# A change to a kernel

A Trainium2 kernel in raw Bass. Each change is traced through the code before it is run; then its result is given, and at the end why.

## The inputs

From the reference program:

~~~python
kernel_name = 'mk_recurrent_d1_jaxref_r4_6bab86'
~~~

The reference program's inputs, by name, type and shape:

~~~text
L0_attn_x: float32 [2, 2048, 256]
L0_attn_in_proj_w: float32 [1024, 256]
L0_attn_conv_w: float32 [512, 4]
L0_attn_conv_b: float32 [512]
L0_attn_x_proj_w: float32 [48, 512]
L0_attn_dt_proj_w: float32 [512, 16]
L0_attn_dt_proj_b: float32 [512]
L0_attn_A_log: float32 [512, 16]
L0_attn_D: float32 [512]
L0_attn_out_proj_w: float32 [256, 512]
L0_attn_mlp_w1: float32 [1024, 256]
L0_attn_mlp_w2: float32 [256, 1024]
L0_ffn_gate_w: float32 [256, 8]
L0_ffn_gate_b: float32 [8]
L0_ffn_w1: float32 [8, 256, 1024]
L0_ffn_b1: float32 [8, 1024]
L0_ffn_w2: float32 [8, 1024, 256]
L0_ffn_b2: float32 [8, 256]
~~~

## The kernel

This version passes the check below. Parts that the changes do not touch are left out, as marked.

~~~python
from contextlib import ExitStack
import concourse.bass as bass
from concourse import mybir
F32 = mybir.dt.float32
I32 = mybir.dt.int32
ALU = mybir.AluOpType
ACT = mybir.ActivationFunctionType
AX_X = mybir.AxisListType.X
P = 128
BATCH, SEQ, DM = 2, 2048, 256
DI = 2 * DM
NS = 16
RK = 16
XD = RK + 2 * NS
TAPS = 4
NE, HID = 8, 1024
BT = 512
NB = BATCH * SEQ // BT
NT = BT // P
AT = NB * NT
KC = DM // P
DC = DI // P
HC = HID // P
SLOTS = 256
TILES = (2 * BATCH * SEQ + NE * (SLOTS - 1)) // SLOTS
ZTILES = TILES + 1
LN_EPS = 1e-5
RMS_EPS = 1.1920929e-07
P_CONVW = 0
P_CONVB = P_CONVW + DC * TAPS
P_DTB = P_CONVB + DC
P_D = P_DTB + DC
P_ALOG = P_D + DC
P_GATE = P_ALOG + NS * DC
P_XPROJ = P_GATE + KC * NE
P_END = P_XPROJ + DC * XD
W1_COLS = KC * HID + HC
A_USES = ["TR0", "TR1", "IN0", "IN1", "IN2", "IN3", "XD", "CT", "DT0", "DT1", "DT2", "DT3"]
C_USES = (["YT%d" % c for c in range(DC)] + ["Z%d" % c for c in range(DC)] + ["OUT0", "OUT1", "T10", "T11"]
          + [w % q for q in range(2) for w in ("M1%d0", "M1%d1", "M1%d2", "M1%d3", "M2%d0", "M2%d1")])
M_USES = ["UP0", "UP1", "UP2", "UP3", "MT", "DN0", "DN1"]
PRE_AC = NB * KC
PRE_M = 4
PER_BODY = 6
FIRST_BODY = 1
assert PER_BODY * (NB - 1 - FIRST_BODY) < TILES <= PER_BODY * (NB - FIRST_BODY)
assert PRE_AC % 2 == 0 and len(A_USES) % 2 == 0 and len(C_USES) % 2 == 0 and PER_BODY * len(M_USES) % 2 == 0
A_WORK = (["LOADX", "XR", "TR0", "TR1", "HALO", "IN0", "IN1", "IN2", "CV0", "IN3", "SL0", "CV1", "SL1", "CV2",
           "SL2", "CV3", "SL3", "HKEEP", "XD", "BOUT", "CT", "DT0", "DT1", "DT2", "DT3", "SP", "DT", "DTU"])
C_WORK = (["LOADN"] + ["YT%d" % c for c in range(DC)] + ["Z%d" % c for c in range(DC)]
          + ["OUT0", "OUT1", "RMS", "NORM", "T10", "T11"]
          + [w % q for q in range(2) for w in ("M1%d0", "M1%d1", "M1%d2", "M1%d3", "M2%d0", "M2%d1")] + ["STORE"])
M_WORK = ["UP0", "UP1", "UP2", "UP3", "MT", "DN0", "DN1", "NEXT"]
def spread(work, first, last):
    slots = {}
    for i, w in enumerate(work):
        slots.setdefault(first + i * (last - first) // len(work), []).append(w)
    return slots
def schedule(with_c, with_a, tiles):
    n = NS * DC
    c = spread(C_WORK, 5, 42) if with_c else {}
    a = spread(A_WORK, 38, n - 1) if with_a else {}
    m = spread([(w, t) for t in range(tiles) for w in M_WORK], 0, n)
    order = []
    for s in range(NS):
        for k in range(DC):
            i = s * DC + k
            order.append(("S", "SCAN", (s, k)))
            order.append(("Y", "ADD", (s - 1, k)))
            order += [("M", w, t) for w, t in m.get(i, [])]
            order += [("C", w, None) for w in c.get(i, [])]
            order += [("A", w, None) for w in a.get(i, [])]
        order.append(("S", "KEEP", (s, None)))
    return order
def mamba_moe(nc, x, params, weights, w_dt, moe1, moe2, moe_b2, gate_b, mlp, out, b_rows, xn_rows, s_rows,
              slot_x, slot_y):
    with ExitStack() as ctx:
        def sb(name, shape, dtype=F32):
            return ctx.enter_context(nc.sbuf_tensor(name, shape, dtype))
        def sem(name):
            return ctx.enter_context(nc.semaphore(name))
        par = sb("par", [P, P_END])
        wts = sb("wts", [P, KC * 2 * DI + DC * DM])
        w_in = wts[:, 0:KC * 2 * DI].rearrange("p (k n) -> p k n", k=KC)
        w_out = wts[:, KC * 2 * DI:].rearrange("p (k n) -> p k n", k=DC)
        wdt = sb("wdt", [RK, DI])
        wm = sb("wm", [P, KC * HID + HC * DM])
        wm1 = wm[:, 0:KC * HID].rearrange("p (k n) -> p k n", k=KC)
        wm2 = wm[:, KC * HID:].rearrange("p (k n) -> p k n", k=HC)
        ident = sb("ident", [P, P])
        ones = sb("ones", [P, P])
        below = sb("below", [P, P])
        w1 = sb("w1", [P, W1_COLS])
        w1v = w1[:, 0:KC * HID].rearrange("p (k n) -> p k n", k=KC)
        w2 = sb("w2", [P, HC, DM])
        b2row = sb("b2row", [1, DM])
        xs = sb("xs", [P, 2, 2, DM])
        xsT = sb("xsT", [P, KC, SLOTS])
        ys = sb("ys", [P, 2, 2, DM])
        late = sb("late", [P, AT * DM])
        xn_all = late[:, :].rearrange("p (t d) -> p t d", t=AT)
        acc = late[:, 0:2 * NT * DI].rearrange("p (b t d) -> p b t d", b=2, t=NT)
        hid = late[:, 2 * NT * DI:2 * NT * DI + 2 * HC * SLOTS].rearrange("p (b k t) -> p b k t", b=2, k=HC)
        xa = sb("xa", [P, NT, DM])
        x1 = sb("x1", [P, NT, DM])
        xrT = sb("xrT", [P, 2, KC, BT])
        xpad = sb("xpad", [P, DC, TAPS - 1 + BT])
        x1T = xpad[:, 0:KC, 0:BT]
        xc = sb("xc", [P, 2, DC, BT])
        dt = sb("dt", [P, 2, DC, BT])
        dtu = sb("dtu", [P, 2, DC, BT])
        xdT = sb("xdT", [XD, BT])
        xdt = sb("xdt", [P, 2, NT, XD])
        th = sb("th", [P, 2, BT])
        halo = sb("halo", [P, 2, DC, TAPS - 1])
        carry = sb("carry", [P, 2, NS * DC])
        h = sb("h", [P, 2, DC, BT])
        bb = sb("bb", [P, 2, BT])
# ... lines 119 to 136 left out
        AE = AT * NE
# ... lines 138 to 141 left out
        EARLY, GATEB, RED, CNT, COUNTS, NTILE, ENDS, BASE, STEPS, TI, EF = 0, 64, 72, 104, 112, 240, 248, 256, 264, 280, 328
# ... lines 143 to 156 left out
        decay = ctx.enter_context(nc.psum_tensor("decay", [P, 2, BT], F32))
        hT = ctx.enter_context(nc.psum_tensor("hT", [P, 2, DI], F32))
        ac = ctx.enter_context(nc.psum_tensor("ac", [P, 2, 512], F32))
        mo = ctx.enter_context(nc.psum_tensor("mo", [P, 2, 512], F32))
# ... lines 161 to 194 left out
        dbu_ready = sem("dbu_ready")
        scanned = sem("scanned")
        carried = sem("carried")
        hT_ready = sem("hT_ready")
        y_added = sem("y_added")
        x1_in = sem("x1_in")
# ... lines 201 to 206 left out
        m_tanh = sem("m_tanh")
        s_out = sem("s_out")
        w1_in = sem("w1_in")
        w2_in = sem("w2_in")
        xs_in = [sem("xs_in0"), sem("xs_in1")]
        ys_out = [sem("ys_out0"), sem("ys_out1")]
        gathered = [sem("gathered0"), sem("gathered1")]
        sx_in = [sem("sx_in0"), sem("sx_in1")]
        d_scaled = sem("d_scaled")
        d_mixed = sem("d_mixed")
        d_gate = sem("d_gate")
        d_prod = sem("d_prod")
        d_ready = sem("d_ready")
        stored = [sem("stored0"), sem("stored1")]
        x_t = x.rearrange("(b h t p) d -> h b p t d", b=BATCH, t=NT, p=P)
        out_t = out.rearrange("(b h t p) d -> h b p t d", b=BATCH, t=NT, p=P)
        xn_t = xn_rows.rearrange("(m p t) d -> m p (t d)", p=P, t=NT)
        s_t = s_rows.rearrange("(m p t) d -> m p (t d)", p=P, t=NT)
        slot_x_t = slot_x.rearrange("(i p r) d -> i p (r d)", p=P, r=2)
        slot_y_t = slot_y.rearrange("(i p r) d -> i p (r d)", p=P, r=2)
        def flat3(ap):
            return ap.rearrange("p t d -> p (t d)")
        def before_a(m):
            if isinstance(m, int) and m == 0:
                return PRE_AC // 2
            return m * ((len(A_USES) + len(C_USES)) // 2) + (PRE_AC - len(C_USES)) // 2
        def before_c(m):
            last = isinstance(m, int) and m == NB - 1
            a_uses = NB * len(A_USES) // 2 if last else (m + 2) * (len(A_USES) // 2)
            return a_uses + m * (len(C_USES) // 2) + PRE_AC // 2
        def before_m(n):
            return (n - FIRST_BODY) * (PER_BODY * len(M_USES) // 2) + PRE_M // 2
        def full(eng, sems, before, u):
            eng.wait_ge(sems[u % 2], before + (u // 2 + 1))
        def free(eng, sems, before, u):
            eng.wait_ge(sems[u % 2], before + (u // 2 + 1))
        def read_out(eng, sems, before, u):
            eng.wait_ge(sems[u % 2], before + (u // 2 + 2))
        def apart(eng):
            eng.sem_inc(aside, 1)
        def walk(eng, do):
            def body(n, p, with_c, with_a, tiles):
                for kind, name, i in schedule(with_c, with_a, tiles):
                    if kind == "S":
                        do(kind, name, i, n, p)
                    elif kind == "Y" and i[0] >= 0:
                        do(kind, name, i, n, p)
                    elif kind == "Y" and with_c:
                        do(kind, name, (NS - 1, i[1]), n - 1, 1 - p)
                    elif kind == "C":
                        do(kind, name, i, n - 1, 1 - p)
                    elif kind == "A":
                        do(kind, name, i, n + 1, 1 - p)
                    elif kind == "M":
                        do(kind, name, i, n, p)
            for name in A_WORK:
                do("A", name, None, 0, 0)
            body(0, 0, False, True, 0)
            do("M", "START", None, 0, 0)
            with eng.Fori(0, (NB - 2) // 2) as i:
                body(i * 2 + 1, 1, True, True, PER_BODY)
                body(i * 2 + 2, 0, True, True, PER_BODY)
            body(NB - 1, 1, True, False, TILES - PER_BODY * (NB - 1 - FIRST_BODY))
            for k in range(DC):
                do("Y", "ADD", (NS - 1, k), NB - 1, 1)
            for name in C_WORK:
                do("C", name, None, NB - 1, 1)
        CONSTS = 14
        STATS = 2 * NB + 5
        AE = AT * NE
        neg_a = par[:, P_ALOG:P_ALOG + NS * DC]
        def x_dst(g):
            return xn_all[:, g * NT:(g + 1) * NT, :]
        def is_last_tile(m, i):
            return int(isinstance(m, int) and (m - FIRST_BODY) * PER_BODY + i == TILES - 1)
        def store(sp, g):
            sp.wait_ge(d_ready, g + 1)
            sp.dma_start(out_t[g // 2, g % 2], sx[:, g % 2, 0]).then_inc(stored[g % 2], 16)
        def finish(dve, g):
            b = g % 2
            dve.wait_ge(d_gate, g + 1)
            dve.wait_ge(sx_in[b], 32 * (g // 2 + 1))
            nc.vector.tensor_tensor(sx[:, b, 0], sx[:, b, 0], gy[:, b, 0], ALU.mult).then_inc(d_prod, 1)
            dve.wait_ge(d_prod, g + 1)
            nc.vector.tensor_tensor(sx[:, b, 0], sx[:, b, 0], sx[:, b, 1], ALU.add).then_inc(d_ready, 1)
        block = ctx.enter_context(nc.Block())
        @block.sync
        def _(sp):
# ... lines 295 to 311 left out
            def load_first(i):
                apart(sp)
                e = sp.value_load(eid[0:1, bass.ds(i, 1)], min_val=0, max_val=NE - 1)
                sp.dma_start(w1[:, :], moe1[bass.ds(e, 1)].rearrange("a p n -> p (a n)")).then_inc(w1_in, 16)
            def load_second(i):
                apart(sp)
                e = sp.value_load(eid[0:1, bass.ds(i, 1)], min_val=0, max_val=NE - 1)
                sp.dma_start(w2[:, :, :].rearrange("p k n -> p (k n)"),
                             moe2[bass.ds(e, 1)].rearrange("a p n -> p (a n)")).then_inc(w2_in, 16)
                sp.dma_start(b2row[:, :], moe_b2[bass.ds(e, 1)]).then_inc(w2_in, 16)
            def load_rows(i, slot):
                sp.dma_start(xs[:, slot, :, :].rearrange("p r d -> p (r d)"),
                             slot_x_t[bass.ds(i, 1)].rearrange("a p n -> p (a n)")).then_inc(xs_in[slot], 16)
            def load_b(m, s):
                sp.dma_start(bb[:, s % 2, :], b_rows[bass.ds(m * NS + s, 1), :].rearrange("a t -> (a t)")
                             .partition_broadcast(P)).then_inc(bb_in[s % 2], 16)
            def do(kind, name, i, m, p):
                if kind == "S" and name == "SCAN" and i[1] == 0:
                    s = i[0]
                    if s == 0:
                        sp.wait_ge(b_out, m * 16 + 16)
                        apart(sp)
                        if not (isinstance(m, int) and m == 0):
                            sp.wait_ge(dbu_ready, m * (NS * DC))
                        else:
                            sp.wait_ge(routed, 2)
                        load_b(m, 0)
                        load_b(m, 1)
                    elif s < NS - 1:
                        sp.wait_ge(dbu_ready, m * (NS * DC) + s * DC)
                        load_b(m, s + 1)
                elif kind == "A" and name == "LOADX":
                    if isinstance(m, int) and m == 1:
                        full(sp, ac_full, before_a(0), A_USES.index("TR1"))
                    elif not isinstance(m, int):
                        full(sp, ac_full, before_c(m - 2), C_USES.index("T11"))
                    sp.dma_start(flat3(xa[:, :, :]), xn_t[bass.ds(m, 1)].rearrange("a p n -> p (a n)")).then_inc(xa_in, 16)
                elif kind == "C" and name == "LOADN":
                    sp.wait_ge(s_out, m * 16 + 16)
                    if isinstance(m, int) is False or m == 0:
                        sp.wait_ge(routed, 2)
                    sp.dma_start(flat3(x1[:, :, :]), xn_t[bass.ds(m, 1)].rearrange("a p n -> p (a n)")).then_inc(x1_in, 16)
                elif kind == "C" and name == "STORE":
                    read_out(sp, ac_free, before_c(m), C_USES.index("M210"))
                    read_out(sp, ac_free, before_c(m), C_USES.index("M211"))
                    sp.dma_start(s_t[bass.ds(m, 1)].rearrange("a p n -> p (a n)"), flat3(x1[:, :, :])).then_inc(s_out, 16)
                elif kind == "M":
                    if name == "START":
                        sp.wait_ge(scattered, 16 * 2 * AT)
                        load_first(0)
                        load_rows(0, 0)
                        load_second(0)
                        load_rows(1, 1)
                        return
                    tile = (m - FIRST_BODY) * PER_BODY + i
                    last = isinstance(m, int) and tile == TILES - 1
                    if name == "MT" and not last:
                        read_out(sp, mo_free, before_m(m), i * len(M_USES) + M_USES.index("UP3"))
                        load_first(tile + 1)
                    elif name == "NEXT" and not last:
                        full(sp, mo_full, before_m(m), i * len(M_USES) + M_USES.index("DN1"))
                        load_second(tile + 1)
                        if not (isinstance(m, int) and tile == TILES - 2):
                            load_rows(tile + 2, i % 2)
            walk(sp, do)
            for g in range(NB):
                if g == 0:
                    sp.wait_ge(scanned, NB * NS * DC + 2)
                    sp.wait_ge(s_out, 16 + 16 * (NB - 1))
                if g == NB - 1:
# ... lines 382 to 393 left out
        def _(pool):
            def iota(dst, pattern, cm=0):
                nc.gpsimd.iota(dst, pattern, base=0, channel_multiplier=cm,
                               allow_small_or_imprecise_dtypes=True).then_inc(consts, 1)
# ... lines 398 to 416 left out
            def scatter(j):
                for k in range(2):
                    pool.indirect_dma_start(
                        out=slot_x, out_offset=bass.IndirectOffsetOnAxis(ap=slots[:, k, j:j + 1], axis=0),
                        in_=xn_all[:, j, :], in_offset=None).then_inc(scattered, 16)
            def do(kind, name, i, m, p):
                if kind == "S" and name == "SCAN":
                    s, c = i
                    first = isinstance(m, int) and m == 0
                    if first and s == 0 and c == 0:
                        pool.wait_ge(routed, 2)
                        pool.wait_ge(zero_out, 16 * (ZTILES * SLOTS * DM // (2048 * P)))
                        for j in range(AT):
                            scatter(j)
                    if s == 0 and c == 0:
                        pool.wait_ge(dtu_ready, m + 1)
                    if c == 0:
                        pool.wait_ge(bb_in[s % 2], m * (NS * 8) + (s // 2 * 16 + 16))
                    pool.wait_ge(scanned, m * (NS * DC) + (s * DC + c + 1))
                    nc.gpsimd.tensor_tensor(dbu[:, c % 2, :], dtu[:, p, c, :], bb[:, s % 2, :],
                                            ALU.mult).then_inc(dbu_ready, 1)
            walk(pool, do)
            for g in range(NB):
                if g == 0:
                    pool.wait_ge(scanned, NB * NS * DC + 2)
                    for b in range(2):
                        pool.wait_ge(ys_out[b], 16 * ((TILES + 1 - b) // 2) + 16)
                if g >= 2:
                    pool.wait_ge(d_prod, g - 1)
                for t in range(NT):
                    for k in range(2):
                        pool.indirect_dma_start(
                            out=gy[:, g % 2, k, t, :], out_offset=None, in_=slot_y,
                            in_offset=bass.IndirectOffsetOnAxis(ap=slots[:, k, g * NT + t:g * NT + t + 1], axis=0)
                        ).then_inc(gathered[g % 2], 16)
        @block.scalar
        def _(act):
# ... lines 454 to 465 left out
            nc.scalar.activation(lg, lg, ACT.Exp).then_inc(router_exp, 1)
            def do(kind, name, i, m, p):
                if kind == "S" and name == "SCAN":
                    s, c = i
                    if s == 0 and c == 0:
                        act.wait_ge(dt_ready, m + 1)
                        act.wait_ge(neg_a_ready, 2)
                    act.wait_ge(scanned, m * (NS * DC) + (s * DC + c + 1))
                    nc.scalar.activation(decay[:, c % 2, :], dt[:, p, c, :], ACT.Exp,
                                         scale=par[:, P_ALOG + s * DC + c:P_ALOG + s * DC + c + 1]).then_inc(decay_ready, 1)
                elif kind == "A":
# ... lines 477 to 491 left out
                    elif name == "XD":
                        u = A_USES.index(name)
                        if not (isinstance(m, int) and m == 0):
                            act.wait_ge(b_out, m * 16)
                        full(act, ac_full, b, u)
                        nc.scalar.copy(xdT[:, :], ac[0:XD, u % 2, :]).then_inc(ac_free[u % 2], 1)
                    elif name == "BOUT":
                        read_out(act, ac_free, b, A_USES.index("XD"))
                        act.dma_start(b_rows[bass.ds(m * NS, NS), :], xdT[RK:RK + NS, :]).then_inc(b_out, 16)
                    elif name[:2] == "DT" and len(name) == 3 and name[2] != "U":
                        c = int(name[2])
                        u = A_USES.index(name)
# ... lines 504 to 526 left out
                    elif name[:2] == "M1":
                        u = C_USES.index(name)
                        full(act, ac_full, b, u)
                        nc.scalar.activation(th[:, u % 2, :], ac[:, u % 2, :], ACT.Tanh, scale=0.5).then_inc(m_tanh, 1)
                elif kind == "M":
                    if name == "START":
                        for r in range(2):
                            full(act, mo_full, 0, 2 + r)
                            nc.scalar.copy(xsT[:, :, r:SLOTS:2], mo[:, r, 0:KC * P].rearrange("p (k t) -> p k t", k=KC)
                                           ).then_inc(mo_free[r], 1)
                        return
                    b = before_m(m)
                    if name[:2] == "UP":
                        pair = int(name[2])
                        u = i * len(M_USES) + M_USES.index(name)
                        full(act, mo_full, b, u)
                        for j in range(2):
                            hc = 2 * pair + j
                            last = nc.scalar.activation(hid[:, 0, hc, :], mo[:, u % 2, j * SLOTS:(j + 1) * SLOTS],
                                                        ACT.Relu, bias=w1[:, KC * HID + hc:KC * HID + hc + 1])
                        last.then_inc(mo_free[u % 2], 1)
                    elif name == "MT":
                        u = i * len(M_USES) + M_USES.index(name)
                        if is_last_tile(m, i):
                            return
                        full(act, mo_full, b, u)
                        nc.scalar.copy(xsT[:, :, :].rearrange("p k (t r) -> p k r t", r=2),
                                       mo[:, u % 2, :].rearrange("p (k r t) -> p k r t", k=KC, r=2)).then_inc(mo_free[u % 2], 1)
                    elif name[:2] == "DN":
                        r = int(name[2])
                        u = i * len(M_USES) + M_USES.index(name) - is_last_tile(m, i)
                        if r == 0:
                            act.wait_ge(ys_out[i % 2], (m - FIRST_BODY) * (16 * PER_BODY // 2) + (i // 2 * 16 + 16))
                        full(act, mo_full, b, u)
                        nc.scalar.copy(ys[:, i % 2, r, :], mo[:, u % 2, 0:DM]).then_inc(mo_free[u % 2], 1)
                        if r == 1:
                            tile = (m - FIRST_BODY) * PER_BODY + i
                            read_out(act, mo_free, b, u)
                            act.dma_start(slot_y_t[bass.ds(tile, 1)].rearrange("a p n -> p (a n)"),
                                          ys[:, i % 2, :, :].rearrange("p r d -> p (r d)")).then_inc(ys_out[i % 2], 16)
            walk(act, do)
            for g in range(NB):
                act.wait_ge(gathered[g % 2], 16 * 2 * NT * (g // 2 + 1))
                for t in range(NT):
                    j = g * NT + t
                    last = nc.scalar.mul(gy[:, g % 2, 0, t, :], gy[:, g % 2, 0, t, :], gates[:, 0, j:j + 1])
                last.then_inc(d_scaled, 1)
                act.wait_ge(d_mixed, g + 1)
                nc.scalar.activation(gy[:, g % 2, 0], gy[:, g % 2, 0], ACT.Silu).then_inc(d_gate, 1)
        @block.tensor
        def _(pe):
            pe.wait_ge(params_in, 64)
            pe.wait_ge(consts, CONSTS)
            for g in range(NB):
                pe.wait_ge(xn_ready, g * NT + NT)
                for k in range(KC):
                    u = g * KC + k
                    free(pe, ac_free, 0, u)
                    for j in range(NT):
                        last = pe.transpose(ac[:, u % 2, j * P:j * P + P], xn_all[:, g * NT + j, k * P:k * P + P], ident[:, :])
                    last.then_inc(ac_full[u % 2], 1)
                for k in range(KC):
                    read_out(pe, ac_free, 0, g * KC + k)
                for j in range(NT):
                    t = g * NT + j
                    for k in range(KC):
                        last = pe.matmul(mo[:, 0, t * NE:t * NE + NE], xrT[:, g % 2, k, j * P:j * P + P],
                                         par[:, P_GATE + k * NE:P_GATE + k * NE + NE], start=(k == 0), stop=(k == KC - 1))
            last.then_inc(mo_full[0], 1)
            pe.wait_ge(router, 12)
            pe.matmul(mo[:, 1, 0:AE], below[:, :], sel, start=True, stop=True)
            pe.matmul(mo[:, 1, AE:2 * AE], ones[:, :], sel, start=True, stop=True).then_inc(mo_full[1], 1)
            def products(dst, lhs, rhs, n):
                for k in range(n):
                    last = pe.matmul(dst, lhs(k), rhs(k), start=(k == 0), stop=(k == n - 1))
                return last
            def transposes(dst, pieces):
                for j, src in enumerate(pieces):
                    last = pe.transpose(dst[:, j * P:j * P + P], src, ident[:, :])
                return last
            def do(kind, name, i, m, p):
                if kind == "Y":
                    s, j = i
                    if j == 0:
                        pe.wait_ge(scanned, m * (NS * DC) + (s * DC + DC + 2))
                    pe.wait_ge(y_added, m * (NS * NT) + (s * NT + j + 1))
                    transposes(hT[:, j % 2, :], [h[:, s % 2, c, j * P:j * P + P] for c in range(DC)]).then_inc(hT_ready, 1)
                elif kind == "A" and name in A_USES:
                    u = A_USES.index(name)
                    b = before_a(m)
# ... lines 617 to 635 left out
                    elif name == "CT":
                        read_out(pe, ac_free, b, A_USES.index("XD"))
                        free(pe, ac_free, b, u)
                        apart(pe)
                        for j in range(NT):
                            last = pe.transpose(dst[:, j * XD:j * XD + XD], xdT[:, j * P:j * P + P], ident[0:XD, 0:XD])
                    else:
                        c = int(name[2])
                        free(pe, ac_free, b, u)
                        last = pe.matmul(dst, wdt[:, c * P:c * P + P], xdT[0:RK, :], start=True, stop=True)
                    last.then_inc(ac_full[u % 2], 1)
                elif kind == "C" and name in C_USES:
                    u = C_USES.index(name)
                    b = before_c(m)
                    dst = ac[:, u % 2, :]
                    if name[:2] == "YT":
                        c = int(name[2])
                        if c == 0:
                            pe.wait_ge(y_added, m * (NS * NT) + (NS * NT + 2))
                        free(pe, ac_free, b, u)
                        last = transposes(dst, [acc[:, p, j, c * P:c * P + P] for j in range(NT)])
# ... lines 657 to 675 left out
                    elif name[:2] == "M1":
                        q, pair = int(name[2]), int(name[3])
                        if q == 0 and pair == 0:
                            pe.wait_ge(wm_in, 16)
                            read_out(pe, ac_free, b, C_USES.index("T10"))
                            read_out(pe, ac_free, b, C_USES.index("T11"))
                        free(pe, ac_free, b, u)
                        for r in range(2):
                            hc = 2 * pair + r
                            last = products(dst[:, r * 256:r * 256 + 256], lambda k: wm1[:, k, hc * P:hc * P + P],
                                            lambda k: x1T[:, k, q * 256:q * 256 + 256], KC)
                    else:
                        q, r = int(name[2]), int(name[3])
                        if r == 0:
# ... lines 690 to 694 left out
                elif kind == "M":
# ... lines 696 to 707 left out
                    if name[:2] == "UP":
                        pair = int(name[2])
                        if pair == 0:
                            if i == 0:
                                read_out(pe, mo_free, b, -1)
                                read_out(pe, mo_free, b, -2)
                            else:
                                read_out(pe, mo_free, b, (i - 1) * len(M_USES) + M_USES.index("MT"))
                            pe.wait_ge(w1_in, tile * 16 + 16)
# ... lines 717 to 721 left out
                    elif name == "MT":
# ... lines 723 to 727 left out
                        last = transposes(mo[:, u % 2, :], [xs[:, (i + 1) % 2, r, k * P:k * P + P]
                                                            for k in range(KC) for r in range(2)])
                    else:
                        r = int(name[2])
                        if r == 0:
# ... lines 733 to 742 left out
                    last.then_inc(mo_full[u % 2], 1)
            walk(pe, do)
        @block.vector
        def _(dve):
# ... lines 747 to 750 left out
            dve.wait_ge(consts, CONSTS)
            nc.vector.tensor_scalar(par[:, P_CONVW:P_DTB], par[:, P_CONVW:P_DTB], 0.5, None, ALU.mult).then_inc(halved, 1)
            for g in range(NB):
                dve.wait_ge(x_in[g], 16)
# ... lines 755 to 762 left out
            dve.wait_ge(stats, n)
            nc.vector.tensor_scalar(ms[:, :], mv[:, :, 1], LN_EPS, None, ALU.add).then_inc(stats, 1)
            dve.wait_ge(stats, n + 1)
            nc.vector.reciprocal(roots[:, 0, :], ms[:, :]).then_inc(stats, 1)
            dve.wait_ge(stats, n + 2)
            nc.vector.tensor_tensor(ms[:, :], mv[:, :, 1], roots[:, 0, :], ALU.mult).then_inc(stats, 1)
            dve.wait_ge(stats, n + 3)
            nc.vector.tensor_scalar(ms[:, :], ms[:, :], RMS_EPS, None, ALU.add).then_inc(stats, 1)
            dve.wait_ge(stats, n + 4)
            nc.vector.reciprocal(roots[:, 1, :], ms[:, :]).then_inc(stats, 1)
# ... lines 773 to 777 left out
            def step(ins):
                done[0] += 1
                ins.then_inc(router, 1)
                dve.wait_ge(router, done[0])
            def by_te(a):
                return a.rearrange("p (t e) -> p t e", e=NE)
            def over_e(a, n=AT):
                return a.rearrange("p (t a) -> p t a", a=1).broadcast_to([P, n, NE])
            def over_t(a, n=AT):
                return a.rearrange("p (a e) -> p a e", a=1).broadcast_to([P, n, NE])
# ... lines 788 to 806 left out
            step(nc.vector.tensor_reduce(rank, cmp.rearrange("p (t f) -> p t f", f=NE), AX_X, ALU.add))
            nc.vector.tensor_scalar(m0, rank, 0.0, None, ALU.is_equal)
            nc.vector.tensor_scalar(m1, rank, 1.0, None, ALU.is_equal)
            step(nc.vector.tensor_scalar(sel, rank, 1.5, None, ALU.is_lt))
            step(nc.vector.tensor_tensor(rank, m0, prob, ALU.mult))
            step(nc.vector.tensor_reduce(gates[:, 0, :], by_te(rank), AX_X, ALU.add))
            step(nc.vector.tensor_tensor(rank, m1, prob, ALU.mult))
            step(nc.vector.tensor_reduce(gates[:, 1, :], by_te(rank), AX_X, ALU.add))
            full(dve, mo_full, 0, 1)
            step(nc.vector.tensor_copy(tot.rearrange("p (e t) -> p e t", e=NE),
                                       mo[:, 1, AE:2 * AE].rearrange("p (t e) -> p e t", e=NE)))
            step(nc.vector.tensor_tensor_scan(incl, seg, tot, 0.0, ALU.mult, ALU.add))
            counts = incl.rearrange("p (e t) -> p e t", e=NE)[:, :, AT - 1:AT].broadcast_to([P, NE, 16])
            c3 = cnt.rearrange("p (e f) -> p e f", e=NE)
            step(nc.vector.tensor_tensor(c3, counts, steps.rearrange("p (a f) -> p a f", a=1).broadcast_to([P, NE, 16]),
                                         ALU.is_gt))
            step(nc.vector.tensor_reduce(ntile, c3, AX_X, ALU.add))
            step(nc.vector.tensor_tensor_scan(ends, ones[:, 0:NE], ntile, 0.0, ALU.mult, ALU.add))
            step(nc.vector.tensor_tensor(base_, ends, ntile, ALU.subtract))
            step(nc.vector.tensor_tensor(incl, incl, tot, ALU.subtract))
            i3 = incl.rearrange("p (e t) -> p e t", e=NE)
            step(nc.vector.scalar_tensor_tensor(
                out=i3, in0=base_.rearrange("p (e a) -> p e a", a=1).broadcast_to([P, NE, AT]), scalar=float(SLOTS),
                in1=i3, op0=ALU.mult, op1=ALU.add))
            step(nc.vector.tensor_tensor(by_te(slotf), by_te(mo[:, 1, 0:AE]), incl.rearrange("p (e t) -> p t e", e=NE),
                                         ALU.add))
            dve.sem_inc(mo_free[1], 1)
            step(nc.vector.tensor_tensor(m0, m0, slotf, ALU.mult))
            step(nc.vector.tensor_tensor(m1, m1, slotf, ALU.mult))
            step(nc.vector.tensor_reduce(red, by_te(m0), AX_X, ALU.add))
            step(nc.vector.tensor_copy(slots[:, 0, :], red))
            step(nc.vector.tensor_reduce(red, by_te(m1), AX_X, ALU.add))
            step(nc.vector.tensor_copy(slots[:, 1, :], red))
            step(nc.vector.tensor_tensor(ecmp.rearrange("p (t e) -> p t e", e=NE), over_e(ti, ZTILES),
                                         over_t(ends, ZTILES), ALU.is_ge))
            step(nc.vector.tensor_reduce(ef, ecmp.rearrange("p (t e) -> p t e", e=NE), AX_X, ALU.add))
            step(nc.vector.tensor_scalar(ef, ef, float(NE - 1), None, ALU.min))
            nc.vector.tensor_copy(eid[:, :], ef).then_inc(routed, 1)
            dve.wait_ge(routed, 1)
            dve.sem_inc(routed, 1)
            def do(kind, name, i, m, p):
                if kind == "S" and name == "SCAN":
                    s, c = i
                    if s == 0 and c == 0 and not (isinstance(m, int) and m == 0):
                        dve.wait_ge(carried, m * NS)
                        apart(dve)
                    dve.wait_ge(decay_ready, m * (NS * DC) + (s * DC + c + 1))
                    dve.wait_ge(dbu_ready, m * (NS * DC) + (s * DC + c + 1))
                    nc.vector.tensor_tensor_scan(h[:, s % 2, c, :], decay[:, c % 2, :], dbu[:, c % 2, :],
                                                 carry[:, p, s * DC + c:s * DC + c + 1], ALU.mult, ALU.add
                                                 ).then_inc(scanned, 1)
                elif kind == "S":
                    s = i[0]
                    dve.wait_ge(scanned, m * (NS * DC) + (s * DC + DC + 2))
                    nc.vector.tensor_copy(carry[:, p, s * DC:s * DC + DC], h[:, s % 2, :, BT - 1]).then_inc(carried, 1)
                elif kind == "Y":
                    s, j = i
                    dve.wait_ge(hT_ready, m * (NS * NT) + (s * NT + j + 1))
                    c_col = xdt[:, p, j, RK + NS + s:RK + NS + s + 1]
                    if s == 0:
                        if isinstance(m, int) and m == 0 and j == 0:
                            dve.wait_ge(scattered, 16 * 2 * AT)
                        nc.vector.tensor_scalar(acc[:, p, j, :], hT[:, j % 2, :], c_col, None, ALU.mult).then_inc(y_added, 1)
                    else:
                        nc.vector.scalar_tensor_tensor(out=acc[:, p, j, :], in0=hT[:, j % 2, :], scalar=c_col,
                                                       in1=acc[:, p, j, :], op0=ALU.mult, op1=ALU.add).then_inc(y_added, 1)
                elif kind == "A":
                    b = before_a(m)
                    if name == "XR":
                        dve.wait_ge(xa_in, m * 16 + 16)
                        for t in range(NT):
                            last = nc.vector.tensor_scalar(xa[:, t, :], xa[:, t, :], roots[:, 1, bass.ds(m * NT + t, 1)],
                                                           None, ALU.mult)
                        last.then_inc(xr_ready, 1)
                    elif name == "HALO":
                        if not isinstance(m, int) or m >= 2:
                            dve.wait_ge(halo_kept, m)
                        nc.vector.tensor_copy(xpad[:, :, 0:TAPS - 1], halo[:, p, :, :]).then_inc(halo_in, 1)
                    elif name[:2] == "CV":
                        c = int(name[2])
                        read_out(dve, ac_free, b, A_USES.index("IN%d" % c))
                        if c == 0:
                            dve.wait_ge(halo_in, m + 1)
                            dve.wait_ge(halved, 1)
                        w = [par[:, P_CONVW + c * TAPS + k:P_CONVW + c * TAPS + k + 1] for k in range(TAPS)]
                        nc.vector.tensor_scalar(xc[:, p, c, :], xpad[:, c, 0:BT], w[0], par[:, P_CONVB + c:P_CONVB + c + 1],
                                                ALU.mult, ALU.add).then_inc(conv, 1)
# ... lines 894 to 915 left out
                elif kind == "C":
# ... lines 917 to 941 left out
                                                ac[:, u % 2, :].rearrange("p (t d) -> p t d", t=2), ALU.add
                                                ).then_inc(ac_free[u % 2], 1)
                    elif name == "RMS":
                        read_out(dve, ac_free, b, C_USES.index("OUT0"))
                        read_out(dve, ac_free, b, C_USES.index("OUT1"))
                        for t in range(NT):
                            last = nc.vector.bn_stats(cst[:, t, :], x1[:, t, :])
                        last.then_inc(rms, 1)
                        dve.wait_ge(rms, m * 6 + 1)
                        apart(dve)
                        for t in range(NT):
                            last = nc.vector.bn_aggr(cmv[:, t, :], cst[:, t, :])
                        last.then_inc(rms, 1)
                        dve.wait_ge(rms, m * 6 + 2)
                        nc.vector.tensor_tensor(cms[:, :], cmv[:, :, 0], cmv[:, :, 0], ALU.mult).then_inc(rms, 1)
                        dve.wait_ge(rms, m * 6 + 3)
                        nc.vector.tensor_tensor(cms[:, :], cms[:, :], cmv[:, :, 1], ALU.add).then_inc(rms, 1)
                        dve.wait_ge(rms, m * 6 + 4)
                        nc.vector.tensor_scalar(cms[:, :], cms[:, :], RMS_EPS, None, ALU.add).then_inc(rms, 1)
                        dve.wait_ge(rms, m * 6 + 5)
                        nc.vector.reciprocal(croot[:, :], cms[:, :]).then_inc(rms, 1)
                    elif name == "NORM":
                        dve.wait_ge(c_root, m + 1)
                        for t in range(NT):
                            last = nc.vector.tensor_scalar(xa[:, t, :], x1[:, t, :], croot[:, t:t + 1], None, ALU.mult)
                        last.then_inc(x1r_ready, 1)
                    elif name[:2] == "M1":
                        q, pair = int(name[2]), int(name[3])
                        u = C_USES.index(name)
                        dve.wait_ge(m_tanh, m * HC + (q * (HC // 2) + pair + 1))
                        nc.vector.scalar_tensor_tensor(
                            out=hid[:, 1, 2 * pair:2 * pair + 2, :].rearrange("p r t -> p (r t)"), in0=th[:, u % 2, :],
                            scalar=1.0, in1=ac[:, u % 2, :], op0=ALU.add, op1=ALU.mult).then_inc(ac_free[u % 2], 1)
                    elif name[:2] == "M2":
                        q, r = int(name[2]), int(name[3])
                        u = C_USES.index(name)
                        full(dve, ac_full, b, u)
                        nc.vector.scalar_tensor_tensor(out=x1[:, 2 * q + r, :], in0=ac[:, u % 2, 0:DM], scalar=0.5,
                                                       in1=x1[:, 2 * q + r, :], op0=ALU.mult, op1=ALU.add
                                                       ).then_inc(ac_free[u % 2], 1)
            walk(dve, do)
            for g in range(NB):
                b = g % 2
                dve.wait_ge(d_scaled, g + 1)
                for t in range(NT):
                    j = g * NT + t
                    last = nc.vector.scalar_tensor_tensor(out=gy[:, b, 0, t, :], in0=gy[:, b, 1, t, :],
                                                          scalar=gates[:, 1, j:j + 1], in1=gy[:, b, 0, t, :],
                                                          op0=ALU.mult, op1=ALU.add)
                last.then_inc(d_mixed, 1)
                if g >= 1:
                    finish(dve, g - 1)
            finish(dve, NB - 1)
def kernel(**inputs):
    import numpy as np
    import concourse.bacc as bacc
    from concourse.bass_utils import run_bass_kernel_spmd
    def a(name):
        return np.asarray(inputs[name])
    def rows(m):
        k = m.shape[0] // P
        return m.reshape(k, P, -1).transpose(1, 0, 2).reshape(P, -1)
    arrays = {
        "x": a("L0_attn_x").reshape(BATCH * SEQ, DM),
        "params": np.concatenate([
            rows(a("L0_attn_conv_w")), rows(a("L0_attn_conv_b").reshape(DI, 1)), rows(a("L0_attn_dt_proj_b").reshape(DI, 1)),
            rows(a("L0_attn_D").reshape(DI, 1)), a("L0_attn_A_log").reshape(DC, P, NS).transpose(1, 2, 0).reshape(P, -1),
            rows(a("L0_ffn_gate_w")), rows(a("L0_attn_x_proj_w").T)], axis=1),
        "weights": np.concatenate([rows(a("L0_attn_in_proj_w").T), rows(a("L0_attn_out_proj_w").T)], axis=1),
        "w_dt": a("L0_attn_dt_proj_w").T,
        "moe1": np.stack([np.concatenate([rows(a("L0_ffn_w1")[e]), rows(a("L0_ffn_b1")[e].reshape(HID, 1))], axis=1)
                          for e in range(NE)]),
        "moe2": np.stack([rows(a("L0_ffn_w2")[e]) for e in range(NE)]),
        "moe_b2": a("L0_ffn_b2"),
        "gate_b": a("L0_ffn_gate_b"),
        "mlp": np.concatenate([rows(a("L0_attn_mlp_w1").T), rows(a("L0_attn_mlp_w2").T)], axis=1),
    }
    arrays = {k: np.ascontiguousarray(v) for k, v in arrays.items()}
    nc = bacc.Bacc("TRN2", target_bir_lowering=False, num_devices=1)
    args = [nc.dram_tensor(k, v.shape, F32, kind="ExternalInput").ap() for k, v in arrays.items()]
    out = nc.dram_tensor("out", (BATCH * SEQ, DM), F32, kind="ExternalOutput").ap()
    def scratch(name, shape):
        return nc.dram_tensor(name, shape, F32, kind="Internal").ap()
    mamba_moe(nc, *args, out, scratch("b_rows", (NB * NS, BT)), scratch("xn_rows", (BATCH * SEQ, DM)),
              scratch("s_rows", (BATCH * SEQ, DM)), scratch("slot_x", (ZTILES * SLOTS, DM)),
              scratch("slot_y", (TILES * SLOTS, DM)))
# ... lines 1028 to 1030 left out
~~~

## The check

Each version is built for the chip and then run in the instruction-level simulator with its race detector on. The run must end, and the outputs must be finite and agree with the reference within bounds. A version can fail by a data race, a semaphore race, a deadlock, NaN or inf, wrong values, a read of memory that it has not written, or a refusal by the build. The simulator fills memory that was never written with NaN and refuses most reads of bytes that still belong to an earlier tile.

## Change 1, to the kernel above

~~~diff
--- before.py
+++ after.py
@@ -56,21 +56,25 @@
     for i, w in enumerate(work):
         slots.setdefault(first + i * (last - first) // len(work), []).append(w)
     return slots
-def schedule(with_c, with_a, tiles):
+LATER = {"act": {"M": 1, "C": 1, "A": 1}, "dve": {"Y": 1, "M": 1, "C": 1, "A": 1}}
+def schedule(with_c, with_a, tiles, later):
     n = NS * DC
-    c = spread(C_WORK, 5, 42) if with_c else {}
-    a = spread(A_WORK, 38, n - 1) if with_a else {}
-    m = spread([(w, t) for t in range(tiles) for w in M_WORK], 0, n)
+    work = {"C": spread(C_WORK, 5, 42) if with_c else {}, "A": spread(A_WORK, 38, n - 1) if with_a else {},
+            "M": spread([(w, t) for t in range(tiles) for w in M_WORK], 0, n)}
     order = []
-    for s in range(NS):
-        for k in range(DC):
-            i = s * DC + k
-            order.append(("S", "SCAN", (s, k)))
-            order.append(("Y", "ADD", (s - 1, k)))
-            order += [("M", w, t) for w, t in m.get(i, [])]
-            order += [("C", w, None) for w in c.get(i, [])]
-            order += [("A", w, None) for w in a.get(i, [])]
-        order.append(("S", "KEEP", (s, None)))
+    for i in range(n + 2):
+        if i < n:
+            order.append(("S", "SCAN", (i // DC, i % DC)))
+        for kind in ("Y", "M", "C", "A"):
+            j = i - later.get(kind, 0)
+            if kind == "Y" and 0 <= j < n:
+                order.append(("Y", "ADD", (j // DC - 1, j % DC)))
+            elif kind == "M":
+                order += [("M", w, t) for w, t in work["M"].get(j, [])]
+            elif kind in "CA":
+                order += [(kind, w, None) for w in work[kind].get(j, [])]
+        if i % DC == DC - 1 and i < n:
+            order.append(("S", "KEEP", (i // DC, None)))
     return order
 def mamba_moe(nc, x, params, weights, w_dt, moe1, moe2, moe_b2, gate_b, mlp, out, b_rows, xn_rows, s_rows,
               slot_x, slot_y):
@@ -244,9 +248,9 @@
             eng.wait_ge(sems[u % 2], before + (u // 2 + 2))
         def apart(eng):
             eng.sem_inc(aside, 1)
-        def walk(eng, do):
+        def walk(eng, do, later={}):
             def body(n, p, with_c, with_a, tiles):
-                for kind, name, i in schedule(with_c, with_a, tiles):
+                for kind, name, i in schedule(with_c, with_a, tiles, later):
                     if kind == "S":
                         do(kind, name, i, n, p)
                     elif kind == "Y" and i[0] >= 0:
@@ -564,7 +568,7 @@
                             read_out(act, mo_free, b, u)
                             act.dma_start(slot_y_t[bass.ds(tile, 1)].rearrange("a p n -> p (a n)"),
                                           ys[:, i % 2, :, :].rearrange("p r d -> p (r d)")).then_inc(ys_out[i % 2], 16)
-            walk(act, do)
+            walk(act, do, LATER["act"])
             for g in range(NB):
                 act.wait_ge(gathered[g % 2], 16 * 2 * NT * (g // 2 + 1))
                 for t in range(NT):
@@ -979,7 +983,7 @@
                         nc.vector.scalar_tensor_tensor(out=x1[:, 2 * q + r, :], in0=ac[:, u % 2, 0:DM], scalar=0.5,
                                                        in1=x1[:, 2 * q + r, :], op0=ALU.mult, op1=ALU.add
                                                        ).then_inc(ac_free[u % 2], 1)
-            walk(dve, do)
+            walk(dve, do, LATER["dve"])
             for g in range(NB):
                 b = g % 2
                 dve.wait_ge(d_scaled, g + 1)
~~~

### Trace

**Step 1. The diff, hunk by hunk.**
- Hunk 1: adds `LATER`. `schedule` runs `i` over `n + 2` = 66 slots and emits Y, M, C, A items at `j = i - later.get(kind, 0)`. SCAN and KEEP keep their slots.
- Hunk 2: `walk` takes `later={}` and passes it on.
- Hunk 3: ScalarE delays M, C and A by one slot.
- Hunk 4: VectorE delays Y, M, C and A by one slot.
- Touched through order alone, among others: `h`, `hT`, `acc`, `carry`, `th`, `xa`, `xpad`, `xdT`, `w1`, `dt`, and the semaphores `scanned`, `y_added`, `hT_ready`, the ac and mo pairs. No instruction, operand or allocation is new.

**Step 2. Engines with empty `later` (sp, pool, pe).** Slots 0 to 63 give SCAN, Y, M, C, A, with KEEP at `i % 4 == 3`, as before. Slots 64 and 65 find no keys: M is spread over 0 to 63, C over 5 to 41, A over 38 to 62. These three streams are unchanged.

**Step 3. Is any item lost on the delayed engines?** Y with j = 63 lands at i = 64; M key 63 lands at i = 64. At i = 0, j = -1 gives nothing. Each kind keeps its own order. On ScalarE M, C, A shift together; on VectorE Y, M, C, A shift together. The only new orders are: SCAN(i+1) before the items of slot i, and on VectorE KEEP(s) before Y(s-1, 3). Slot 64 is still inside `body`, so nothing crosses a body boundary. Every count per semaphore stays monotone in the same sequence, because SCAN increments `decay_ready` or `scanned` and KEEP increments `carried`, and no delayed item increments these.

**Step 4. What orders the reuse of `h`?** The VectorE scan writes `h[:, s % 2, c, :]` and waits only on `decay_ready` and `dbu_ready`. TensorE reads that parity in Y(s, j): `transposes(hT[:, j % 2, :], [h[:, s % 2, c, j * P:j * P + P] for c in range(DC)]).then_inc(hT_ready, 1)`. Each Y(s, j) reads all four `c`, columns `j*128` to `j*128+127`. The next writer of that parity is SCAN(s+2, c), which writes all 512 columns.

Old order for s = 0: Y(0, j) sits in slots 4 to 7. On VectorE, Y(0, 3) in slot 7 does `dve.wait_ge(hT_ready, 0*4 + 3 + 1)` = 4. SCAN(2, 0) is slot 8, behind that wait. So all four transpose groups of `h[:, 0]` were complete before the overwrite. That wait was the write-after-read guard.

**Step 5. The same point in the new order.** VectorE at i = 7: SCAN(1, 3), then Y with j = 6, which is Y(0, 2) and waits `hT_ready >= 3`, then KEEP(1). At i = 8: SCAN(2, 0) first, then Y with j = 7, which is Y(0, 3) and waits `hT_ready >= 4`. So SCAN(2, 0) writes `h[:, 0, 0, 0:512]` after VectorE has seen only 3. TensorE's Y(0, 3) reads `h[:, 0, 0, 384:512]` and raises the count to 4.

Does another path order them? The scan's waits lead to ScalarE and GpSimd.
- ScalarE SCAN(2, 0): `act.wait_ge(scanned, s * DC + c + 1)` = 9. The count starts from an offset of 2, as the final `NB * NS * DC + 2` and `s * DC + DC + 2` show, so 9 means seven scans, up to (1, 2). This depends on VectorE alone.
- GpSimd SCAN(2, 0): the same `scanned` wait plus `bb_in`, which sp issues behind `dbu_ready`. TensorE is not in that chain.
- Could ScalarE have waited on a later TensorE increment? In body 0, `with_c` is False and `tiles` is 0, so there is no M or C work, and A work starts at key 38. In slots 0 to 37 ScalarE waits on nothing from TensorE, and the earlier prologue waits precede Y(0, 3).
- KEEP(1) waits `scanned >= 10`, again VectorE's own count.

From the other side, TensorE Y(0, 3) waits `y_added >= 0*4 + 3 + 1` = 4; with the offset of 2 (`NS * NT + 2` in the YT wait) this is Y(0, 1) on VectorE, done at i = 6. So the transposes may run while or after SCAN(2, 0) writes. No semaphore links the read of `h[:, 0, 0, 384:512]` to that write. The Trainium skill, page "Trainium Architecture — The Big Picture", states that engines run independently and meet only through semaphores. This pair is unordered on every schedule.

**Step 6. Middle and last trips.** For s = 7: Y(7, 3) on VectorE moves to i = 36, behind SCAN(9, 0), both on parity 1: the same gap. For s = 13: SCAN(15, 0) at i = 60 precedes Y(13, 3). For s = 14: Y(14, 3) is at i = 64, before the next body's SCAN(0, 0), so that one is guarded. For s = 15: Y(15, 3) of the previous block has j = 3, lands at i = 4 behind SCAN(1, 0), parity 1: exposed, unless a ScalarE wait for M work happens to cover it. In loop bodies such waits may cover some cases; body 0 has none.

**Step 7. Can a deadlock come before slot 8 of body 0?** VectorE runs SCAN 0 to 4; Y at i = 1 to 4 has `i[0] = -1` and is skipped without `with_c`. At i = 5, Y(0, 0) waits `hT_ready >= 1`; TensorE needs `scanned >= 6` (four scans, done) and `y_added >= 1` (offset). It also waits `scattered >= 1024`, issued by GpSimd before its first product. Y(0, 1) and Y(0, 2) need `y_added >= 2` and 3, both met by then. Nothing blocks. In general, moving SCAN(i+1) earlier makes it wait on `scanned` two scans back, which VectorE has issued already; the extra waits at s = 0, c = 0 (`dt_ready`, `carried`) fall at a body start, where order is unchanged.

**Step 8. The remaining buffers.**
- `hT[:, j % 2]`: TensorE waits `y_added` for the use two back; that semaphore link survives the delay.
- `carry`: KEEP(s) waits `scanned` for its four scans, and SCAN(s+2, 0) follows `carried` order as before, with more instructions or the same between them.
- `decay`, `dbu`: guarded by `scanned`, untouched.
- `dt[:, 1 - p]`, `dtu`: written by A work of the next block, the other parity from the running scan.
- `load_b`: `bb` reuse waits on `dbu_ready`, on streams that did not move.
- Parts of the A and C work on ScalarE and VectorE are left out of the listing; no claim is made about them.

**Step 9. Weighing.** Counts, shapes and space are the same, so the build should accept the kernel, and no wait cycle appears before slot 8. The first fault met is in body 0: SCAN(2, 0) overwrites `h[:, 0, 0, :]` one step before `dve.wait_ge(hT_ready, 4)`, the only line that ordered it after TensorE's transpose of columns 384 to 511. The missing order does not depend on timing. Wrong values could follow if the scan wins, but that is only possible and comes later. The forecast is a data race on `h` between TensorE's read and VectorE's write.

Verdict before the run: it fails with a data race (chance of passing: 4 in 100).

### Result

The version failed with a data race.

~~~text
RaceCondition: Single-core race (core 0)
WRITE(h) without proper synchronization with prior op READ(h) which is PE instruction #171, but this WRITE is only synchronized with PE instructions through #170.
Prior Instruction I-4675 :  PE Matmult wait:S[y_added]>=4 out=[dt.float32@hT_set+512:[[1024, 128], [1, 128]]] in=[dt.float32@ident_set:[[128, 128], [1, 128]], dt.float32@h_set+384:[[4096, 128], [1, 128]]] start_tensor_calc=True stop_tensor_calc=True is_transpose=True tile_size=(128, 128) tile_position=(0, 0) 
Current Instruction I-8408 : DVE TensorScalarPtr wait:S[dbu_ready]>=9 out=[dt.float32@h_set:[[4096, 128], [1, 512]]] in=[dt.float32@decay_set:[[1024, 128], [1, 512]], dt.float32@carry_set+8:[[128, 128], [1, 1]], dt.float32@dbu_set:[[1024, 128], [1, 512]]] op0=AluOpType.mult reverse0=False op1=AluOpType.add reverse1=False apply_transpose=False is_tensor_scalar_addr=False is_scalar_tensor_tensor=True is_tensor_tensor_scan=True negate_second_output=False  update:S[scanned]++1
~~~

## Trying a fix

Step 5 found it: PE instruction #171 is the `y_added` >= 4 transpose reading `h_set+384`; the DVE write at `h_set`, with `dbu_ready` >= 9, is SCAN(2, 0), synchronized only through #170. Step 6's repeats, body crossings included, need the same `hT_ready` wait before each overwrite.

~~~diff
--- before.py
+++ after.py
@@ -855,4 +855,7 @@
                         dve.wait_ge(carried, m * NS)
                         apart(dve)
+                    if c == 0 and s > 0 and not (isinstance(m, int) and m * NS + s < 2):
+                        dve.wait_ge(hT_ready, m * (NS * NT) + (s - 1) * NT)
+                        apart(dve)
                     dve.wait_ge(decay_ready, m * (NS * DC) + (s * DC + c + 1))
                     dve.wait_ge(dbu_ready, m * (NS * DC) + (s * DC + c + 1))
~~~

SCAN(2, 0) now waits for `hT_ready` >= 4, and SCAN(1, 0) of block m for m * 64, covering the previous Y(15, 3). No cycle appears: TensorE's fourth group needs `y_added` >= 4, reached at Y(0, 1), already issued. The delay stays and no buffer grows. The remaining risk is another order-only guard in left-out lines, hidden by the first failure; a pass is likely. Chance of passing: 86 in 100.

The patched version passed the check.

The patched version passed, in the simulator only; it was not run on a chip. The patch cures the fault: each `h` parity again waits for its last transpose. It gives up letting those scans start before TensorE finishes the fourth group; the one-slot delays stay. The condition for s = 1 across blocks and the added `apart(dve)` were not tested alone. The try's argument against a cycle was made for SCAN(2, 0) of body 0 only. At later scans M, C and A items of TensorE stand before the fourth group, with waits that are partly left out of the listing; that none of them closes a cycle is shown by the run alone.

## Why change 1 failed

The Trainium skill, page "Trainium Architecture — The Big Picture", gives the rule: engines run in parallel and are ordered only by semaphores. Before the change, the wait of Y(s-2, 3), placed there for reading `hT`, stood ahead of SCAN(s, 0) in VectorE's stream and so protected `h` as well. A chip is exposed too: a late transpose would read state 2 in place of state 0 (not run).

The trace in hindsight. The forecast before the first run was right. Steps 4 and 5 decided it: they named the only guard of `h`, placed it behind SCAN(2, 0), and gave the exact pair and columns. Steps 2 and 3 hold false details that did not affect the verdict. The last key of M is 62 (47·64 // 48; 61 in the last body) and that of C is 40 (5 + 27·37 // 28), not 63 and 41, so the M key 63 of step 3 does not exist. Step 3's list of new orders is also incomplete: on VectorE KEEP(s) now precedes the C and A items of slot 4s + 3 as well as Y(s-1, 3). Step 6 errs in letting a ScalarE wait for M work cover a case: ScalarE's M work is delayed too, so the M waits that it has passed before SCAN(s, 0) are for TensorE items that come before Y(s-2, 3). Step 8 errs on `carry`: VectorE waits on `carried` only at a block's start (a wait that the "only" of step 4 passes over), so SCAN(s+2, 0) has no such wait, and in body 0 eight instructions instead of nine stand between KEEP(0) and SCAN(2, 0), which is neither more nor the same. The offset of 2 on `scanned` and `y_added` was inferred from printed constants, its increments being left out. Step 7's absence of an earlier deadlock is borne out by the run reaching slot 8. The further exposures of step 6 (s = 7, 13, 15) are the same fault, and the added wait covers them. Step 8 left the omitted A and C lines open; the patched version settles them for the simulator only.

To carry over. When a step is delayed in one engine's stream of a raw Bass kernel, list what each of its waits also guarded for the instructions that now overtake it. For a double-buffered tile, check that the next writer of a parity is still ordered after the last cross-engine reader of that parity, by its own wait, by an earlier wait of its engine or through a chain of semaphores.
